# A change to a kernel

A Trainium2 kernel in raw Bass. Each change is traced through the code before it is run; then its result is given, and at the end why.

## The inputs

The reference program's inputs, by name, type and shape:

~~~text
x: float32 [2, 1024, 256]
ctx_768: float32 [2, 77, 192]
L0_xattn_ln1_w: float32 [256]
L0_xattn_ln1_b: float32 [256]
L0_xattn_ln2_w: float32 [192]
L0_xattn_ln2_b: float32 [192]
L0_xattn_ln3_w: float32 [256]
L0_xattn_ln3_b: float32 [256]
L0_xattn_Wq: float32 [256, 256]
L0_xattn_Wkv: float32 [192, 512]
L0_xattn_Wproj: float32 [256, 256]
L0_xattn_bproj: float32 [256]
L0_xattn_W1: float32 [256, 1024]
L0_xattn_b1: float32 [1024]
L0_xattn_W2: float32 [1024, 256]
L0_xattn_b2: float32 [256]
L1_xattn_ln1_g: float32 [256]
L1_xattn_ln1_b: float32 [256]
L1_xattn_ln2_g: float32 [256]
L1_xattn_ln2_b: float32 [256]
L1_xattn_ln3_g: float32 [256]
L1_xattn_ln3_b: float32 [256]
L1_xattn_sa_wq: float32 [256, 256]
L1_xattn_sa_bq: float32 [256]
L1_xattn_sa_wk: float32 [256, 256]
L1_xattn_sa_bk: float32 [256]
L1_xattn_sa_wv: float32 [256, 256]
L1_xattn_sa_bv: float32 [256]
L1_xattn_sa_wo: float32 [256, 256]
L1_xattn_sa_bo: float32 [256]
L1_xattn_ca_wq: float32 [256, 256]
L1_xattn_ca_bq: float32 [256]
L1_xattn_ca_wk: float32 [256, 192]
L1_xattn_ca_bk: float32 [256]
L1_xattn_ca_wv: float32 [256, 192]
L1_xattn_ca_bv: float32 [256]
L1_xattn_ca_wo: float32 [256, 256]
L1_xattn_ca_bo: float32 [256]
L1_xattn_mlp_w1: float32 [1024, 256]
L1_xattn_mlp_b1: float32 [1024]
L1_xattn_mlp_w2: float32 [256, 1024]
L1_xattn_mlp_b2: float32 [256]
~~~

## The kernel

This version passes the check below. Parts that the changes do not touch are left out, as marked.

~~~python
from contextlib import ExitStack
import concourse.bass as bass
from concourse import mybir
F32, F32R, BF16 = mybir.dt.float32, mybir.dt.float32r, mybir.dt.bfloat16
ALU, ACT, AX = mybir.AluOpType, mybir.ActivationFunctionType, mybir.AxisListType
P = 128
B, S, D, CTX, L = 2, 1024, 256, 192, 77
HEADS, HD, HID = 16, 16, 1024
T = B * S
NT = T // P
CH = 512
NC = T // CH
TPC = CH // P
CT = D // P
KT = S // P
HB = HID // P
EPS = 1e-5
SCALE = HD ** -0.5
GROUPS = 7
SK = GROUPS * HD
SKM = SK + 3
VW = 32
OW = HD + 1
CREDIT = 64
COLS, ROWS = {}, {}
# ... lines 26 to 30 left out
NCOLS = sum(w for _, w in COLS.values())
# ... lines 32 to 34 left out
NWB = 16
class Tally:
    def __init__(self, sem, start, total):
        self.sem, self.start, self.total = sem, start, total
    def at(self, n):
        return self.sem, n + self.start
    @property
    def end(self):
        return self.start + self.total
# ... lines 44 to 47 left out
    def slot(self, c):
        return c % 2 if self.two else 0
    def freed(self, c, ct):
        return 2 * c + ct - (3 if self.two and c > 0 else 1)
def build(nc, x_d, ctx_d, w_d, wm_d, wkv_d, wck_d, wcv_d, cols_d, rows_d, out_d):
    es = ExitStack()
    with es:
        def sb(name, shape, dt):
            return es.enter_context(nc.sbuf_tensor(name, shape, dt))
        def scratch(name, n):
            return nc.dram_tensor(name, [D, 3, n], BF16, kind="Internal").ap()
# ... lines 59 to 61 left out
        X = sb("X", [P, NT, D], F32)
        WH = sb("WH", [P, NWB, 512], F32R)
        WL = sb("WL", [P, NWB, 512], F32R)
        XTH = sb("XTH", [P, 2, CT, CH], F32R)
        XTL = sb("XTL", [P, 2, CT, CH], F32R)
        XN = sb("XN", [P, 2, TPC, D], F32)
        SCR = sb("SCR", [P, 6144], F32)
        STK = sb("STK", [P, 8, T], BF16)
        V = sb("V", [P, NT, D], F32)
        VS = sb("VS", [P, 2, B, KT, VW], F32)
        OU = sb("OU", [P, NT, HEADS, OW], F32)
        KSC = sb("KSC", [P, 2, HEADS, B * L], BF16)
        VC = sb("VC", [L, 2, B, D], F32)
# ... lines 75 to 88 left out
        PS = es.enter_context(nc.psum_tensor("PS", [P, 8, 512], F32))
        XF = SCR[:, 0:2048].rearrange("p (a c n) -> p a c n", a=2, c=CT)
        RES = SCR[:, 2048:3072].rearrange("p (r n) -> p r n", r=2)
        QP = SCR[:, 3072:6144].bitcast(BF16).rearrange("p (s t n) -> p s t n", s=4, t=3)
        GF = SCR[:, 2048:3072].rearrange("p (r n) -> p r n", r=2)
        PT = SCR[:, 0:4096].rearrange("p (s n) -> p s n", s=2)
        OS = SCR[:, 4096:5120].rearrange("p (s n) -> p s n", s=2)
        RAW = STK[:, :, :].rearrange("p s n -> p (s n)").bitcast(F32).rearrange("p (b n) -> p b n", b=NWB)
        Vf = V[:, :, :].rearrange("p t c -> p (t c)")
        RAW2 = Vf.rearrange("p (b n) -> p b n", b=8)
        WCA = RAW[:, 8:10, :]
        WCB = RAW[0:CTX - P, 10:12, :]
        OUf = OU[:, :, :, :].rearrange("p t h w -> p (t h w)")
        CX = OUf[0:L, 0:384].rearrange("p (b c) -> p b c", b=B)
        CN = OUf[0:L, 384:768].rearrange("p (b c) -> p b c", b=B)
        YT = OUf[:, 768:768 + 4 * B * L].rearrange("p (k n) -> p k n", k=4)
        KR = OUf[:, 1408:1408 + 4 * B * L].rearrange("p (k n) -> p k n", k=4)
        KP = OUf[:, 2048:2048 + 6 * B * L].bitcast(BF16).rearrange("p (k t n) -> p k t n", k=4, t=3)
        def whl(w, blk, ct, off, n):
            return w[:, blk, ct * D + off:ct * D + off + n]
        def w1(w, ct, h):
            f = ct * HID + h * P
            return w[:, WB_W1 + f // 512, f % 512:f % 512 + P]
        def w2(w, h):
            f = h * D
            return w[:, WB_W2 + f // 512, f % 512:f % 512 + D]
        def col(name, i):
            return colv[:, COLS[name][0] + i:COLS[name][0] + i + 1]
        def row(name):
            return rowv[:, ROWS[name], :]
        sems, starts = {}, {}
        def stage(**totals):
            out = Stage()
            for name, total in totals.items():
                if name not in sems:
                    sems[name] = es.enter_context(nc.semaphore(name))
                    starts[name] = CREDIT
                out[name] = Tally(sems[name], starts[name], total)
                starts[name] += total
            return out
        ld = {n: es.enter_context(nc.semaphore("ld_" + n)) for n in ("x0", "x1", "x2", "x3", "ctx", "wq", "w", "wc", "cols", "rows", "mlp0", "mlp1")}
        s_const = es.enter_context(nc.semaphore("s_const"))
        s_const2 = es.enter_context(nc.semaphore("s_const2"))
        s_credit = es.enter_context(nc.semaphore("s_credit"))
        s_passed = es.enter_context(nc.semaphore("s_passed"))
        s_out = es.enter_context(nc.semaphore("s_out"))
        def front(nout, qk, prev=None, w=None, b=None):
            t = dict(bn=NT, bn2=NT if qk else 0, var=NC if qk else 0, rs=NC if qk else 0, xn=NT, tr=NC * CT,
                     xf=NC * CT, xh=NC * CT, xl=NC * CT, mm=nout * NC, ev=nout * NC)
            if qk:
                t |= dict(part1=qk * NC, part2=qk * NC, part3=qk * NC)
                t |= {f"stored{s}": 16 * qk * NC // 4 for s in range(4)}
            else:
                t |= dict(xr=NT)
            st = stage(**t)
            st.nout, st.qk, st.prev, st.w, st.b = nout, qk, prev, w, b
            return st
        def mlp(prev, w, b):
            st = stage(bn=NT, bn2=NT, var=NC, rs=NC, xn=NT, tr=NC * CT, xf=NC * CT, xh=NC * CT, xl=NC * CT,
                       m1=HB * NC, gelu=HB * NC, gh=HB * NC, gl=HB * NC, m2=(HB - 1) * NC, ev=NT, acc=NT, xr=NT)
            st.two, st.prev, st.w, st.b = False, prev, w, b
            return st
        def attention(keys_steps, loads, groups):
            n = HEADS
            return stage(stack0=loads * n // 2, stack1=loads * n // 2, smax=groups * n, maxed=groups * n,
                         msplit=5 * n, mtr=n, mrow=n, mdma0=8 * n, mdma1=8 * n,
                         st=4 * keys_steps * n, exped=4 * keys_steps * n, vs=n, pv=4 * keys_steps * n,
                         os=n, otr=n, ou=n)
# ... lines 157 to 164 left out
        ones_set = stage(ones_rows=1)
        C1 = attention(KT, 80, NT)
        P1 = front(4, 0)
        A2 = front(2, 2, P1, "l1_ln2_w", "l1_ln2_b")
        split1 = stage(w_high=8, low_pool=8)
        C2 = attention(1, 32, 2)
        P2 = front(4, 0)
        M1 = mlp(P2, "l1_ln3_w", "l1_ln3_b")
        def join(eng, st, names):
            for name in names.split():
                eng.wait_ge(st[name].sem, st[name].end)
        ALL_C = "stack0 stack1 smax maxed msplit mtr mrow mdma0 mdma1 st exped vs pv os otr ou"
        def pe_transposes(pe, st, c):
            s = st.slot(c)
            pe.wait_ge(*st["xn"].at(4 * c + 4))
            for ct in range(CT):
                pe.wait_ge(*st["xf"].at(st.freed(c, ct)))
                for t in range(TPC):
                    last = nc.tensor.transpose(PS[:, 2 * s + ct, t * P:(t + 1) * P],
                                               XN[:, s, t, ct * P:(ct + 1) * P], identf[:])
                last.then_inc(st["tr"].sem, 1)
        def split_mm(out, pairs):
            n = len(pairs)
            for k, (lh, ll, rh, rl) in enumerate(pairs):
                nc.tensor.matmul(out, lh, rh, start=(k == 0), stop=False)
                nc.tensor.matmul(out, ll, rh, start=False, stop=False)
                last = nc.tensor.matmul(out, lh, rl, start=False, stop=(k == n - 1))
            return last
        def pe_front(pe, st, tform, tokform, nxt=None):
            outs = [(blk, m, None) for blk, m in tform] + [(blk, None, t) for blk in tokform for t in range(TPC)]
            for c in range(NC):
                a = c % 2
                pe.wait_ge(*st["xl"].at(2 * c + 2))
                for o, (blk, m, t) in enumerate(outs):
                    k = len(outs) * c + o
                    pe.wait_ge(*st["ev"].at(k - 3))
                    if m is not None:
                        out = PS[:, 4 + k % 4, :]
                        pairs = [(whl(WH, blk, ct, m * P, P), whl(WL, blk, ct, m * P, P),
                                  XTH[:, a, ct, :], XTL[:, a, ct, :]) for ct in range(CT)]
                    else:
                        out = PS[:, 4 + k % 4, 0:D]
                        pairs = [(XTH[:, a, ct, t * P:(t + 1) * P], XTL[:, a, ct, t * P:(t + 1) * P],
                                  whl(WH, blk, ct, 0, D), whl(WL, blk, ct, 0, D)) for ct in range(CT)]
                    split_mm(out, pairs).then_inc(st["mm"].sem, 1)
                    if nxt and c == NC - 1 and o == len(outs) // 2 - 1:
                        pe_transposes(pe, nxt, 0)
                if c < NC - 2:
                    pe_transposes(pe, st, c + 2)
            if nxt and nxt.two:
                pe_transposes(pe, nxt, 1)
        def pe_mlp(pe, st, nxt=None):
            def m1(c, h):
                pe.wait_ge(*st["gelu"].at(8 * c + h - 1))
                split_mm(PS[:, 2 + h % 2, :], [(w1(WH, ct, h), w1(WL, ct, h), XTH[:, 0, ct, :], XTL[:, 0, ct, :])
                                               for ct in range(CT)]).then_inc(st["m1"].sem, 1)
            def m2(c, h):
                pe.wait_ge(*st["gh"].at(8 * c + h + 1))
                for t in range(TPC):
                    if h == 0:
                        pe.wait_ge(*st["ev"].at(4 * c + t - 3))
                    g = XTH[:, 1, h % 2, t * P:(t + 1) * P]
                    nc.tensor.matmul(PS[:, 4 + t, 0:D], g, w2(WH, h), start=(h == 0), stop=False)
                    nc.tensor.matmul(PS[:, 4 + t, 0:D], g, w2(WL, h), start=False, stop=False)
                pe.wait_ge(*st["gl"].at(8 * c + h + 1))
                for t in range(TPC):
                    mm = nc.tensor.matmul(PS[:, 4 + t, 0:D], XTL[:, 1, h % 2, t * P:(t + 1) * P], w2(WH, h),
                                          start=False, stop=(h == HB - 1))
                    if h == HB - 1:
                        mm.then_inc(st["acc"].sem, 1)
                    elif t == TPC - 1:
                        mm.then_inc(st["m2"].sem, 1)
            def chunk(c, last):
                pe.wait_ge(*st["xl"].at(2 * c + 2))
                m1(c, 0)
                for h in range(1, HB):
                    m1(c, h)
                    if h < HB - 1:
                        m2(c, h - 1)
                if not last:
                    pe_transposes(pe, st, c + 1)
                elif nxt:
                    pe_transposes(pe, nxt, 0)
                m2(c, HB - 2)
                m2(c, HB - 1)
            with pe.Fori(0, NC - 1) as c:
                chunk(c, False)
            chunk(NC - 1, True)
            if nxt:
                join(pe, st, "gelu")
                pe_transposes(pe, nxt, 1)
        def pe_mrow(pe, st, h, par, out):
            pe.wait_ge(*st["msplit"].at(5 * h + 5))
            pe.wait_ge(*st["mrow"].at(h))
            pe.wait_ge(*st["ou"].at(out))
            pe.sem_inc(s_passed, 1)
            nc.tensor.transpose(PS[0:3 * NT, 7, 0:P // 2].bitcast(BF16), nparts[:, par, :], identb[:]
                                ).then_inc(st["mtr"].sem, 1)
        def pe_ot(pe, st, h, par):
            pe.wait_ge(*st["os"].at(h + 1))
            pe.wait_ge(*st["ou"].at(h))
            for i in range(TPC):
                last = nc.tensor.transpose(PS[:, 7, i * P:(i + 1) * P], OS[:, par, i * P:(i + 1) * P], identf[:])
            last.then_inc(st["otr"].sem, 1)
        def pe_cross(pe, st, layer):
            def smax(h, par, g):
                if g == 0:
                    pe.wait_ge(*st[f"stack{par}"].at(32 * half_of(h, par) + 32))
                pe.wait_ge(*st["maxed"].at(2 * h + g - 1))
                for i in range(8):
                    tile = 8 * g + i
                    b = g
                    last = nc.tensor.matmul(PS[:, 2 * g + i // 4, (i % 4) * P:(i % 4) * P + L],
                                            STK[0:SK, h % 8, tile * P:(tile + 1) * P],
                                            KSC[0:SK, layer, h, b * L:(b + 1) * L], start=True, stop=True)
                last.then_inc(st["smax"].sem, 1)
            def score(h, par, j):
                if j == 0:
                    pe.wait_ge(*st[f"mdma{par}"].at(16 * half_of(h, par) + 16))
                pe.wait_ge(*st["exped"].at(4 * h + j - 1))
                b = j // 2
                nc.tensor.matmul(PS[0:L, 4 + j % 2, :], KSC[0:SKM, layer, h, b * L:(b + 1) * L],
                                 STK[0:SKM, h % 8, j * CH:(j + 1) * CH], start=True, stop=True
                                 ).then_inc(st["st"].sem, 1)
            def values(h, par, j):
                if j == 0:
                    pe.wait_ge(*st["vs"].at(h + 1))
                    pe.wait_ge(*st["os"].at(h))
                pe.wait_ge(*st["exped"].at(4 * h + j + 1))
                nc.tensor.matmul(PS[32 * j:32 * j + VW, 6, :], VS[0:L, par, j // 2, 0, :],
                                 PT[0:L, par, j * CH:(j + 1) * CH], start=True, stop=True
                                 ).then_inc(st["pv"].sem, 1)
            def unit(u, par, on):
                for g in range(2):
                    if on(0):
                        smax(u, par, g)
                    for j in (2 * g, 2 * g + 1):
                        if on(4):
                            score(u - 4, par, j)
                        if on(5):
                            values(u - 5, 1 - par, j)
                    if g == 0 and on(2):
                        pe_mrow(pe, st, u - 2, par, u - 6)
                if on(6):
                    pe.wait_ge(*st["mrow"].at(heads_until(u - 1)))
                    pe_ot(pe, st, u - 6, par)
            pipeline(unit)
        def heads_until(n):
            return min(n, HEADS) if isinstance(n, int) else n
        def half_of(h, par):
            return (h - par) // 2
        def pipeline(unit, first=0, last=HEADS + 8):
            for u in range(first, last):
                unit(u, u % 2, lambda k, u=u: 0 <= u - k < HEADS)
        def self_lag(s, lag):
            g = s - lag
            return -(g // KT), g % KT
        def pipeline_self(eng, unit):
            for u in range(2):
                unit(u, u % 4, lambda k, u=u: 0 <= u - k < HEADS)
            with eng.Fori(0, 3) as i:
                for k in range(2, 6):
                    unit(4 * i + k, k % 4, lambda k: True)
            for u in range(14, HEADS + 3):
                unit(u, u % 4, lambda k, u=u: 0 <= u - k < HEADS)
        SELF_STEP = [(dict(m="max", s="score", v="values")[w[0]], int(w[1]))
                     for w in "m0 s0 m1 s1 v0 v1 v2 v3 s2 m2 s3 m3".split()]
        def pe_self(pe, st):
            def smax(h, m, i, n):
                if i == 0 and n == 0:
                    pe.wait_ge(*st[f"stack{m % 2}"].at(80 * half_of(h, m % 2) + 80))
                if n == 0:
                    pe.wait_ge(*st["maxed"].at(16 * h + i - 1))
                b = i // KT
                mm = nc.tensor.matmul(PS[:, 2 * (i % 2) + n, :], STK[0:SK, m, i * P:(i + 1) * P],
                                      STK[0:SK, m + 4, b * S + n * CH:b * S + (n + 1) * CH],
                                      start=True, stop=True)
                if n == 1:
                    mm.then_inc(st["smax"].sem, 1)
            def score(h, m, kt, j):
                if kt == 0 and j == 0:
                    pe.wait_ge(*st[f"mdma{m % 2}"].at(16 * half_of(h, m % 2) + 16))
                pe.wait_ge(*st["exped"].at(32 * h + 4 * kt + j - 1))
                b = j // 2
                nc.tensor.matmul(PS[:, 4 + j % 2, :], STK[0:SKM, m + 4, b * S + kt * P:b * S + (kt + 1) * P],
                                 STK[0:SKM, m, j * CH:(j + 1) * CH], start=True, stop=True
                                 ).then_inc(st["st"].sem, 1)
            def values(h, par, kt, j):
                if kt == 0 and j == 0:
                    pe.wait_ge(*st["vs"].at(h + 1))
                    pe.wait_ge(*st["os"].at(h))
                pe.wait_ge(*st["exped"].at(32 * h + 4 * kt + j + 1))
                nc.tensor.matmul(PS[32 * j:32 * j + VW, 6, :], VS[:, par, j // 2, kt, :],
                                 PT[:, kt % 2, j * CH:(j + 1) * CH], start=(kt == 0), stop=(kt == KT - 1)
                                 ).then_inc(st["pv"].sem, 1)
            def unit(u, m, on):
                par = m % 2
                for s in range(KT):
                    if s == 2 and on(1):
                        pe_mrow(pe, st, u - 1, 1 - par, u - 2)
                    back, kt = self_lag(s, 12)
                    vback, vkt = self_lag(s, 13)
                    for what, j in SELF_STEP:
                        if what == "max" and on(0):
                            smax(u, m, 2 * s + j // 2, j % 2)
                        if what == "score" and on(back):
                            score(u - back, (m - back) % 4, kt, j)
                        if what == "values" and on(vback):
                            values(u - vback, (m - vback) % 2, vkt, j)
                    if s == 6 and on(2):
                        pe.wait_ge(*st["mrow"].at(heads_until(u)))
                        pe_ot(pe, st, u - 2, par)
            pipeline_self(pe, unit)
        def act_xf(act, st, c):
            s = st.slot(c)
            for ct in range(CT):
                act.wait_ge(*st["tr"].at(2 * c + ct + 1))
                act.wait_ge(*st["xl"].at(st.freed(c, ct)))
                if st.w is None:
                    i = nc.scalar.copy(XF[:, s, ct, :], PS[:, 2 * s + ct, :])
                else:
                    i = nc.scalar.activation(XF[:, s, ct, :], PS[:, 2 * s + ct, :], ACT.Identity,
                                             scale=col(st.w, ct), bias=col(st.b, ct))
                i.then_inc(st["xf"].sem, 1)
        def act_front(act, st, biases, nxt=None):
            for c in range(NC):
                for o, (name, m) in enumerate(biases):
                    k = st.qk * c + o
                    act.wait_ge(*st["mm"].at(st.nout * c + o + 1))
                    act.wait_ge(*st[f"stored{k % 4}"].at(16 * (k // 4)))
                    nc.scalar.activation(QP[:, k % 4, 0, :], PS[:, 4 + (st.nout * c + o) % 4, :], ACT.Identity,
                                         bias=col(name, m)).then_inc(st["part1"].sem, 1)
                if c < NC - 2:
                    act_xf(act, st, c + 2)
            if nxt:
                act_xf(act, nxt, 0)
                if nxt.two:
                    act_xf(act, nxt, 1)
        def act_mlp(act, st, b1, nxt=None):
            def chunk(c, last):
                for h in range(HB):
                    act.wait_ge(*st["m1"].at(8 * c + h + 1))
                    act.wait_ge(*st["gl"].at(8 * c + h - 1))
                    nc.scalar.activation(GF[:, h % 2, :], PS[:, 2 + h % 2, :], ACT.Gelu, bias=col(b1, h)
                                         ).then_inc(st["gelu"].sem, 1)
                if not last:
                    act_xf(act, st, c + 1)
                elif nxt:
                    act_xf(act, nxt, 0)
            with act.Fori(0, NC - 1) as c:
                chunk(c, False)
            chunk(NC - 1, True)
            if nxt:
                act_xf(act, nxt, 1)
        def out_view(h):
            return OU[:, :, h, :].rearrange("p (j i) w -> p j i w", i=TPC)
        BACK = PS[:, 7, :].rearrange("p (i j w) -> p j i w", i=TPC, j=4)[:, :, :, 0:OW]
        def act_cross(act, st, split, loaded):
            def unit(u, par, on):
                if u >= 8 and u < 16:
                    if u == 8:
                        act.wait_ge(loaded, 16)
                    nc.scalar.copy(WH[:, u, :], RAW2[:, u - 8, :]).then_inc(split["w_high"].sem, 1)
                if on(7):
                    act.wait_ge(*st["otr"].at(u - 6))
                    nc.scalar.copy(out_view(u - 7), BACK).then_inc(st["ou"].sem, 1)
                if on(4):
                    h = u - 4
                    for j in range(4):
                        act.wait_ge(*st["st"].at(4 * h + j + 1))
                        act.wait_ge(*st["pv"].at(4 * h + j - 7))
                        nc.scalar.activation(PT[0:L, par, j * CH:(j + 1) * CH], PS[0:L, 4 + j % 2, :], ACT.Exp,
                                             scale=SCALE).then_inc(st["exped"].sem, 1)
            pipeline(unit)
        def act_self(act, st):
            def unit(u, m, on):
                par = m % 2
                for s in range(KT):
                    if s == 5 and on(2):
                        act.wait_ge(*st["pv"].at(32 * (u - 2) + 32))
                        act.wait_ge(*st["otr"].at(u - 3))
                        nc.scalar.copy(OS[:, par, :], PS[:, 6, :]).then_inc(st["os"].sem, 1)
                    if s == 7 and on(2):
                        act.wait_ge(*st["otr"].at(u - 1))
                        nc.scalar.copy(out_view(u - 2), BACK).then_inc(st["ou"].sem, 1)
                    back, kt = self_lag(s, 12)
                    if on(back):
                        g = KT * (u - back) + kt
                        for j in range(4):
                            act.wait_ge(*st["st"].at(4 * g + j + 1))
                            act.wait_ge(*st["pv"].at(4 * g + j - 7))
                            nc.scalar.activation(PT[:, kt % 2, j * CH:(j + 1) * CH], PS[:, 4 + j % 2, :], ACT.Exp,
                                                 scale=SCALE).then_inc(st["exped"].sem, 1)
            pipeline_self(act, unit)
        def dve_stats(dve, st, c):
            s0 = 4 * st.slot(c)
            if st is A0:
                dve.wait_ge(ld[f"x{c}"], 16)
            elif isinstance(c, int):
                dve.wait_ge(*st.prev["xr"].at(4 * c + 4))
            for t in range(TPC):
                nc.vector.bn_stats(bst[:, s0 + t, :], X[:, 4 * c + t, :]).then_inc(st["bn"].sem, 1)
            for t in range(TPC):
                dve.wait_ge(*st["bn"].at(4 * c + t + 1))
                dve.sem_inc(s_passed, 1)
                nc.vector.bn_aggr(mv[:, s0 + t, :], bst[:, s0 + t, :]).then_inc(st["bn2"].sem, 1)
        def dve_norm(dve, st, c):
            a = st.slot(c)
            dve.wait_ge(*st["tr"].at(2 * c - 2 if st.two and c > 0 else 2 * c))
            if st.w is not None:
                dve.wait_ge(*st["rs"].at(c + 1))
                for t in range(TPC):
                    nc.vector.tensor_scalar(XN[:, a, t, :], X[:, 4 * c + t, :], mv[:, 4 * a + t, 0:1],
                                            rstd[:, 4 * a + t:4 * a + t + 1], ALU.subtract, ALU.mult
                                            ).then_inc(st["xn"].sem, 1)
            else:
                nc.vector.reciprocal(rsum[:, a, :].rearrange("p (t h) -> p t h", t=TPC),
                                     OU[:, 4 * c:4 * c + 4, :, HD]).then_inc(st["bn"].sem, 4)
                dve.wait_ge(*st["bn"].at(4 * c + 4))
                for t in range(TPC):
                    nc.vector.tensor_tensor(
                        XN[:, a, t, :].rearrange("p (h d) -> p h d", h=HEADS), OU[:, 4 * c + t, :, 0:HD],
                        rsum[:, a, t * HEADS:(t + 1) * HEADS].rearrange("p (h o) -> p h o", o=1)
                        .to_broadcast([P, HEADS, HD]), ALU.mult).then_inc(st["xn"].sem, 1)
        def dve_xl(dve, st, c):
            s = st.slot(c)
            for ct in range(CT):
                dve.wait_ge(*st["xh"].at(2 * c + ct + 1))
                nc.vector.tensor_tensor(XTL[:, s, ct, :], XF[:, s, ct, :], XTH[:, s, ct, :].bitcast(F32),
                                        ALU.subtract).then_inc(st["xl"].sem, 1)
        def dve_front(dve, st, biases, tok, nxt=None, after={}):
            for c in range(NC):
                if c < NC - 1:
                    dve_xl(dve, st, c + 1)
                if c < NC - 2 and st.w:
                    dve_stats(dve, st, c + 2)
                if c >= NC - 2 and nxt and (nxt.two or c == NC - 2):
                    dve_stats(dve, nxt, c - 2)
                for o, (name, m) in enumerate(biases):
                    k = st.qk * c + o
                    dve.wait_ge(*st["part1"].at(k + 1))
                    dve.wait_ge(*st["part3"].at(k - 1))
                    nc.vector.scalar_tensor_tensor(RES[:, k % 2, :], PS[:, 4 + (st.nout * c + o) % 4, :],
                                                   col(name, m), QP[:, k % 4, 0, :],
                                                   ALU.add, ALU.subtract).then_inc(st["ev"].sem, 1)
                for t in range(TPC if tok else 0):
                    k = st.nout * c + st.qk + t
                    dve.wait_ge(*st["mm"].at(k + 1))
                    ps = PS[:, 4 + k % 4, 0:D]
                    if tok == "v":
                        nc.vector.tensor_tensor(V[:, 4 * c + t, :], ps, row("sa_bv"), ALU.add
                                                ).then_inc(st["ev"].sem, 1)
                    else:
                        nc.vector.tensor_tensor(X[:, 4 * c + t, :], ps, X[:, 4 * c + t, :], ALU.add
                                                ).then_inc(st["ev"].sem, 1)
                if c < NC - 2:
                    dve_norm(dve, st, c + 2)
                elif nxt:
                    if c == NC - 2:
                        dve_norm(dve, nxt, 0)
                    else:
                        dve_xl(dve, nxt, 0)
                        if nxt.two:
                            dve_norm(dve, nxt, 1)
                if c in after:
                    after[c]()
        def dve_mlp(dve, st, nxt=None):
            def chunk(c, last):
                for h in range(HB):
                    dve.wait_ge(*st["gh"].at(8 * c + h + 1))
                    nc.vector.tensor_tensor(XTL[:, 1, h % 2, :], GF[:, h % 2, :], XTH[:, 1, h % 2, :].bitcast(F32),
                                            ALU.subtract).then_inc(st["gl"].sem, 1)
                    if h == 2 and not last:
                        dve_stats(dve, st, c + 1)
                    if h == 5 and not last:
                        dve_norm(dve, st, c + 1)
                    if last and nxt and h in (1, 3):
                        dve_stats(dve, nxt, h // 2)
                    if last and nxt and h in (5, 6):
                        dve_norm(dve, nxt, h - 5)
                if not last:
                    dve_xl(dve, st, c + 1)
                elif nxt:
                    dve_xl(dve, nxt, 0)
                for t in range(TPC):
                    dve.wait_ge(*st["acc"].at(4 * c + t + 1))
                    nc.vector.tensor_tensor(X[:, 4 * c + t, :], PS[:, 4 + t, 0:D], X[:, 4 * c + t, :], ALU.add
                                            ).then_inc(st["ev"].sem, 1)
            join(dve, st.prev, "xr")
            with dve.Fori(0, NC - 1) as c:
                chunk(c, False)
            chunk(NC - 1, True)
        def dve_mrow(dve, st, h, par):
            dve.wait_ge(*st["mtr"].at(h + 1))
            dve.wait_ge(*st[f"mdma{par}"].at(16 * half_of(h, par)))
            nc.vector.tensor_copy(nrow[:, par, :], PS[0:3 * NT, 7, 0:P // 2].bitcast(BF16)
                                  ).then_inc(st["mrow"].sem, 1)
        def dve_cross(dve, st):
            def unit(u, par, on):
                if on(6):
                    dve.wait_ge(*st["pv"].at(4 * (u - 5)))
                    dve.wait_ge(*st["otr"].at(u - 7))
                    nc.vector.tensor_copy(OS[:, par, :], PS[:, 6, :]).then_inc(st["os"].sem, 1)
                for g in range(2):
                    if on(0):
                        dve.wait_ge(*st["smax"].at(2 * u + g + 1))
                        if g == 0:
                            dve.wait_ge(*st["msplit"].at(5 * (u - 1)))
                        nc.vector.tensor_reduce(
                            nmax[:, par, 8 * g:8 * g + 8],
                            PS[:, 2 * g:2 * g + 2, :].rearrange("p k (i n) -> p (k i) n", i=4)[:, :, 0:L],
                            AX.X, ALU.max, negate=True).then_inc(st["maxed"].sem, 1)
                    if g == 0 and on(2):
                        dve_mrow(dve, st, u - 2, par)
            pipeline(unit)
        def dve_self(dve, st):
            def unit(u, m, on):
                par = m % 2
                for s in range(KT):
                    if s == 2 and on(1):
                        dve_mrow(dve, st, u - 1, 1 - par)
                    if on(0):
                        for i in (2 * s, 2 * s + 1):
                            dve.wait_ge(*st["smax"].at(16 * u + i + 1))
                            if i == 0:
                                dve.wait_ge(*st["msplit"].at(5 * (u - 1)))
                            nc.vector.tensor_reduce(nmax[:, par, i:i + 1], PS[:, 2 * (i % 2):2 * (i % 2) + 2, :],
                                                    AX.XY, ALU.max, negate=True).then_inc(st["maxed"].sem, 1)
            pipeline_self(dve, unit)
        def pool_copy(out, in_):
            return nc.gpsimd.tensor_scalar(out, in_, 1.0, 0.0, ALU.mult, ALU.add)
        def pool_rstd(pool, st, c):
            at = slice(4 * st.slot(c), 4 * st.slot(c) + 4)
            pool.wait_ge(*st["bn2"].at(4 * c + 4))
            pool.sem_inc(s_passed, 1)
            nc.gpsimd.tensor_scalar(var_eps[:, at], mv[:, at, 1], EPS, 1.0, ALU.add, ALU.mult
                                    ).then_inc(st["var"].sem, 1)
            pool.wait_ge(*st["var"].at(c + 1))
            pool.sem_inc(s_passed, 1)
            nc.gpsimd.tensor_tensor(rstd[:, at], var_eps[:, at], half[:, at], ALU.pow).then_inc(st["rs"].sem, 1)
        def pool_xh(pool, st, c):
            s = st.slot(c)
            for ct in range(CT):
                pool.wait_ge(*st["xf"].at(2 * c + ct + 1))
                pool.sem_inc(s_passed, 1)
                if not st.two:
                    if isinstance(c, int) and c == 0:
                        pool.wait_ge(*st.prev["mm"].at(12))
                        pool.sem_inc(s_passed, 1)
                    else:
                        pool.wait_ge(*st["m1"].at(8 * c))
                        pool.sem_inc(s_passed, 1)
                elif c == 0 and st is A1:
                    pool.wait_ge(*st.prev["m1"].at(32))
                    pool.sem_inc(s_passed, 1)
                elif c == 1 and st is A1:
                    pool.wait_ge(*st.prev["acc"].at(NT))
                    pool.sem_inc(s_passed, 1)
                elif c == 0 and st.prev:
                    pool.wait_ge(*st.prev["mm"].at(12))
                    pool.sem_inc(s_passed, 1)
                elif c > 0:
                    pool.wait_ge(*st["mm"].at(st.nout * (c - 1)))
                    pool.sem_inc(s_passed, 1)
                pool_copy(XTH[:, s, ct, :], XF[:, s, ct, :]).then_inc(st["xh"].sem, 1)
        def pool_front(pool, st, bias, nxt=None):
            for c in range(NC):
                if c < NC - 1:
                    pool_xh(pool, st, c + 1)
                if c < NC - 2 and st.w:
                    pool_rstd(pool, st, c + 2)
                if c >= NC - 2 and nxt and (nxt.two or c == NC - 2):
                    pool_rstd(pool, nxt, c - 2)
                if c == NC - 1 and nxt:
                    pool_xh(pool, nxt, 0)
                for o in range(st.qk):
                    k = st.qk * c + o
                    pool.wait_ge(*st["ev"].at(st.nout * c + o + 1))
                    pool.sem_inc(s_passed, 1)
                    pool_copy(QP[:, k % 4, 1, :], RES[:, k % 2, :]).then_inc(st["part2"].sem, 1)
                    pool.wait_ge(*st["part2"].at(k + 1))
                    pool.sem_inc(s_passed, 1)
                    nc.gpsimd.tensor_tensor(QP[:, k % 4, 2, :], RES[:, k % 2, :], QP[:, k % 4, 1, :],
                                            ALU.subtract).then_inc(st["part3"].sem, 1)
                if bias:
                    for t in range(TPC):
# ... lines 651 to 702 left out
            def unit(u, par, on):
                if on(4):
                    h = u - 4
                    pool.wait_ge(*st["pv"].at(4 * (h - 1)))
                    pool.sem_inc(s_passed, 1)
                    nc.gpsimd.tensor_copy(VS[0:L, par, :, 0, 0:HD], VC[:, layer, :, bass.ds(h * HD, HD)]
                                          ).then_inc(st["vs"].sem, 1)
                if on(0):
                    pool_msplit(pool, st, u, par, 2)
                if u >= 8 and u < 16:
                    pool.wait_ge(*split["w_high"].at(high_before + u - 7))
                    pool.sem_inc(s_passed, 1)
                    nc.gpsimd.tensor_tensor(WL[:, u, :], RAW2[:, u - 8, :], WH[:, u, :].bitcast(F32), ALU.subtract
                                            ).then_inc(split["low_pool"].sem, 1)
# ... lines 717 to 719 left out
            def unit(u, m, on):
                par = m % 2
                if on(1):
                    h = u - 1
                    pool.wait_ge(*st["pv"].at(32 * (h - 1)))
                    pool.sem_inc(s_passed, 1)
                    nc.gpsimd.tensor_copy(VS[:, 1 - par, :, :, 0:HD], Vv[:, :, :, bass.ds(h * HD, HD)]
                                          ).then_inc(st["vs"].sem, 1)
                if on(0):
                    pool_msplit(pool, st, u, par, NT)
            pipeline_self(pool, unit)
        def sp_store_parts(sp, st, dests):
            for c in range(NC):
                for o, (dst, m) in enumerate(dests):
                    k = st.qk * c + o
                    sp.wait_ge(*st["part3"].at(k + 1))
                    sp.dma_start(dst[m * P:(m + 1) * P, :, c * CH:(c + 1) * CH], QP[:, k % 4, :, :]
                                 ).then_inc(st[f"stored{k % 4}"].sem, 16)
        def load_q(sp, st, h, par, slot, src):
            parts = src[bass.ds(h * HD, HD), :, :].rearrange("(g d) t n -> g (d t) n", g=1)
            sp.dma_start(STK[0:96, slot, :], parts.to_broadcast([2, 48, T])).then_inc(st[f"stack{par}"].sem, 16)
            sp.dma_start(STK[96:SK, slot, :], src[bass.ds(h * HD, HD), 0, :]).then_inc(st[f"stack{par}"].sem, 16)
        def load_k(sp, st, h, par, slot, src):
            for g in range(2):
                sp.dma_start(STK[48 * g:48 * g + 48, slot, :], src[bass.ds(h * HD, HD), g:g + 1, :]
                             .to_broadcast([HD, 3, T])).then_inc(st[f"stack{par}"].sem, 16)
            sp.dma_start(STK[96:SK, slot, :], src[bass.ds(h * HD, HD), 2, :]).then_inc(st[f"stack{par}"].sem, 16)
        def store_mrow(sp, st, h, par, slot):
            sp.wait_ge(*st["mrow"].at(h + 1))
            sp.dma_start(STK[SK:SKM, slot, :],
                         nrow[:, par, :]
                         ).then_inc(st[f"mdma{par}"].sem, 16)
        def sp_cross(sp, st, src):
            def load(h, par):
                sp.wait_ge(*st["st"].at(4 * (h - 7)))
                sp.wait_ge(*st[f"stack{par}"].at(32 * half_of(h, par)))
                load_q(sp, st, h, par, h % 8, src)
            def unit(u, par, on):
                if on(2):
                    store_mrow(sp, st, u - 2, par, (u - 2) % 8)
                if on(-4):
                    load(u + 4, par)
# ... lines 762 to 765 left out
            def load(h, m):
                par = m % 2
                sp.wait_ge(*st["st"].at(32 * (h - 3)))
                sp.wait_ge(*st[f"stack{par}"].at(80 * half_of(h, par)))
                load_q(sp, st, h, par, m, q_parts[1])
                load_k(sp, st, h, par, m + 4, k_parts)
            def unit(u, m, on):
                if on(1):
                    store_mrow(sp, st, u - 1, (m + 1) % 2, (m - 1) % 4)
                if on(-2):
                    load(u + 2, (m + 2) % 4)
# ... lines 777 to 787 left out
            def load_x(c):
                b, h = c // 2, c % 2
                sp.dma_start(X[:, 4 * c:4 * c + 4, :], x_d[b, h * CH:(h + 1) * CH, :].rearrange("(t p) c -> p t c", p=P)
                             ).then_inc(ld[f"x{c}"], 16)
# ... lines 792 to 879 left out
            def project(C, Pj, blk, nxt):
                join(pe, C, "maxed exped os ou")
                pe_transposes(pe, Pj, 0)
                pe_transposes(pe, Pj, 1)
                pe_front(pe, Pj, [], [blk], nxt)
# ... lines 885 to 903 left out
            def high(blk):
                nc.scalar.copy(WH[:, blk, :], RAW[:, blk, :]).then_inc(split0["w_high"].sem, 1)
# ... lines 906 to 930 left out
            def project(C, Pj, nxt):
                join(act, C, "pv otr")
                act_xf(act, Pj, 0)
                act_xf(act, Pj, 1)
                act_front(act, Pj, [], nxt)
# ... lines 936 to 964 left out
            def low(blk):
                dve.wait_ge(*split0["w_high"].at(blk + 1))
                nc.vector.tensor_tensor(WL[:, blk, :], RAW[:, blk, :], WH[:, blk, :].bitcast(F32), ALU.subtract
                                        ).then_inc(split0["low_dve"].sem, 1)
# ... lines 969 to 989 left out
            def context_parts():
                for i in range(4):
                    dve.wait_ge(*cx["c_r"].at(i + 1))
                    nc.vector.tensor_copy(KP[:, i, 1, :], KR[:, i, :]).then_inc(cx["c_p2"].sem, 1)
                for i in range(4):
                    dve.wait_ge(*cx["c_p2"].at(i + 1))
                    nc.vector.tensor_tensor(KP[:, i, 2, :], KR[:, i, :], KP[:, i, 1, :], ALU.subtract
                                            ).then_inc(cx["c_p3"].sem, 1)
# ... lines 998 to 1001 left out
            def project(C, Pj, nxt):
                join(dve, C, "ou")
                for c in range(2):
                    dve_norm(dve, Pj, c)
                dve_xl(dve, Pj, 0)
                dve_front(dve, Pj, [], "x", nxt)
# ... lines 1008 to 1051 left out
            def project(Pj, bias, nxt):
                pool_xh(pool, Pj, 0)
                pool_front(pool, Pj, bias, nxt)
# ... lines 1055 to 1070 left out
def kernel(**inputs):
# ... lines 1072 to 1076 left out
    def square(w):
        k, n = w.shape
        return w.reshape(k // P, P, n).transpose(1, 0, 2).reshape(P, -1, 512)
# ... lines 1080 to 1102 left out
    args = [nc.dram_tensor(k, v.shape, mybir.dt.from_np(v.dtype), kind="ExternalInput").ap()
            for k, v in arrays.items()]
    out = nc.dram_tensor("out", (B, S, D), F32, kind="ExternalOutput").ap()
# ... lines 1106 to 1109 left out
~~~

## The check

Each version is built for the chip and then run in the instruction-level simulator with its race detector on. The run must end, and the outputs must be finite and agree with the reference within bounds. A version can fail by a data race, a semaphore race, a deadlock, NaN or inf, wrong values, a read of memory that it has not written, or a refusal by the build. The simulator fills memory that was never written with NaN and refuses most reads of bytes that still belong to an earlier tile.

## Change 1, to the kernel above

~~~diff
--- before.py
+++ after.py
@@ -362,8 +362,8 @@
                 for s in range(KT):
                     if s == 2 and on(1):
                         pe_mrow(pe, st, u - 1, 1 - par, u - 2)
-                    back, kt = self_lag(s, 12)
-                    vback, vkt = self_lag(s, 13)
+                    back, kt = self_lag(s, 11)
+                    vback, vkt = self_lag(s, 12)
                     for what, j in SELF_STEP:
                         if what == "max" and on(0):
                             smax(u, m, 2 * s + j // 2, j % 2)
@@ -447,7 +447,7 @@
                     if s == 7 and on(2):
                         act.wait_ge(*st["otr"].at(u - 1))
                         nc.scalar.copy(out_view(u - 2), BACK).then_inc(st["ou"].sem, 1)
-                    back, kt = self_lag(s, 12)
+                    back, kt = self_lag(s, 11)
                     if on(back):
                         g = KT * (u - back) + kt
                         for j in range(4):
~~~

### Trace

1. The diff, hunk by hunk.
- Hunk 1, `pe_self`: score lag 12 to 11, values lag 13 to 12. It touches the queue position of `score` (PSUM banks 4 and 5; `mdma`, `exped`, `st`) and `values` (bank 6, `PT`, `VS`; `vs`, `os`, `exped`, `pv`) relative to `pe_mrow` and `pe_ot`.
- Hunk 2, `act_self`: exp lag 12 to 11. It touches the position of the exps (banks 4 and 5, `PT`) relative to the `OS` copy at `s == 5` and the `BACK` copy at `s == 7`.
- No operand, engine, shape, count or space changes.

2. `self_lag` by hand, with `g = s - lag`, back `-(g // 8)`, kt `g % 8`.
- Lag 11: s=0,1,2 give back 2, kt 5,6,7; s=3..7 give back 1, kt 0..4.
- Lag 12: s=0..3 give back 2, kt 4..7; s=4..7 give back 1, kt 0..3.
- Head h scores run from (u=h+1, s=3) to (h+2, s=2); values from (h+1, 4) to (h+2, 3). Head 15 ends in u=17, inside `range(14, HEADS + 3)`. In the `Fori`, u=2..13 and back is at most 2, so h is at least 0. Each (h, kt) appears once, in order, and the totals of 512 stand.

3. Does the score/exp/values interplay deadlock? Values still trail scores by one step. With G = 8h+kt, a step issues s0, s1 of G, v0..v3 of G-1, then s2, s3. `s1` waits `exped` 4G; `v3` waits `4(G-1)+4` = 4G; `s2` waits 4G+1. The exp j of G waits `st` 4G+j+1 and `pv` 4G+j-7, values of G-2 issued one step earlier. Every wait points backwards. `PT[:, kt % 2]` reuse is closed by `pv.at(4 * g + j - 7)`.

4. Does the earlier first score starve on `mdma`? `score(h, m, 0, 0)` at (h+1, 3) waits `mdma{m % 2}` at `16 * half_of + 16`. The chain: `pe_mrow` at `s == 2` of u=h+1, `dve_mrow` at `s == 2`, after maxes through i=3 of u (issued at s=1), then `store_mrow` in the SP unit u=h+1. SP's previous unit u=h holds `load(h + 2)`, waiting `st.at(32 * (h - 1))`: scores of head h-2, finished at (h, 2). All producers precede (h+1, 3). For h=0: transpose at (1,2), score at (1,3). No cycle. The rest of `sp_self` and `pool_msplit` is left out.

5. Is `STK` slot reuse still ordered? The load of head h into slots m, m+4 waits `st.at(32 * (h - 3))`, all scores of head h-4, counted by value, not by position. The row `STK[SK:SKM]` is read only after the `mdma` wait.

6. Bank 6: does `values(h, par, 0, 0)` at (h+1, 4) get its `os.at(h)`? That count comes from the copy for head h-1, in ACT unit u=h+1 at `s == 5`. ACT reaches it after the exps of s=4, which are (h, kt 1), G = 8h+1, all four j. The Trainium skill, PSUM page, states that ScalarE queues are strict FIFO.

7. What do those exps need? Exp j=2 waits `st.at(4 * g + 3)`, produced by `s2` of (h, 1). In PE step (h+1, 4), `SELF_STEP` is "m0 s0 m1 s1 v0 v1 v2 v3 s2 m2 s3 m3". So `v0`, with kt 0 and `pe.wait_ge(*st["os"].at(h))`, stands ahead of `s2`. With the old lag 13 this wait sat at s=5, after `s2` and `s3` of s=4, and the copy opened ACT's s=5.

8. Real numbers.
- h=0: `os.at(0)` is the starting value; the wait passes at (1,4).
- h=1: PE at (2,4) has issued scores through G=9, j=1, so `st` = 38. It stops at `os.at(1)`. ACT at (2,4) runs exps j=0,1, then waits `st.at(4*9+2+1)` = 39. The first `os` increment is the copy at (2,5), behind that wait. No other engine increments `os` in this stage, and only `score` increments `st`. PE waits on ACT, ACT waits on PE, in the first trip of the `Fori` (i=0, k=2).

9. Anything faulty before (2,4)? `vs.at(2)` comes from pool unit u=2, which waits `pv.at(0)` and follows `pool_msplit` of u=1; it is reachable. The `VS` write for head h waits `pv.at(32 * (h - 1))`, head h-2 done, same parity. Banks 4 and 5: `exped.at(... + j - 1)` covers the exp two scores back, the last reader of that bank. Bank 7 waits (`mrow`, `ou`) keep their place and values.

10. Weighing. The waits are by count and still guard every buffer up to the stall, so no race, NaN or stale read is met first. The cycle of steps 6 to 8 lies wholly in printed lines and depends on no timing: PE holds at `os.at(1)` and ACT at `st.at(39)` on every schedule. The run is expected to hang in the self-attention stage at head 1.

Verdict before the run: it deadlocks (chance of passing: 2 in 100).

### Result

The version deadlocked.

~~~text
DeadlockException: Deadlock detected!
simulate(): machine quiescent with 6 timeline(s) still parked — deadlock:
  Core 0: PE waits for ACT, ACT waits for PE.
  The program has branches, so an instruction said to be still to come may never run.
  Core 0: PE is stuck at I-2818 (EventSemaphore, just before kernel.py:357): os (Sem166) is 80 and must be >= 81. ACT I-6886 (TensorCopy, kernel.py:446) would add 1, but comes 7 instructions after I-6868, where ACT is stuck; 23 more instructions would add to it.
  Core 0: ACT is stuck at I-6868 (RegisterAlu, just before kernel.py:456): st (Sem162) is 166 and must be >= 167. PE I-2640 (Matmult, kernel.py:349) adds 1 on each pass of its loop, and PE is stuck in that loop at I-2818; 299 more instructions would add to it.
  Core 0: PL is stuck at I-11705 (EventSemaphore, just before kernel.py:595): maxed (Sem156) is 137 and must be >= 144. DVE I-9555 (TensorReduce, kernel.py:591) adds 1 on each pass of its loop, and DVE is stuck in that loop at I-9602; 127 more instructions would add to it.
  Core 0: SP is stuck at I-389 (DMACopy, kernel.py:749): mrow (Sem159) is 82 and must be >= 83. DVE I-9578 (TensorCopy, kernel.py:560) adds 1 on each pass of its loop, and DVE is stuck in that loop at I-9602; 22 more instructions would add to it.
  Core 0: DVE is stuck at I-9602 (TensorReduce, kernel.py:591): smax (Sem155) is 137 and must be >= 138. PE I-2641 (Matmult, kernel.py:339) adds 1 on each pass of its loop, and PE is stuck in that loop at I-2818; 127 more instructions would add to it.
~~~

## Trying a fix

Step 8 found it. PE's os at 80, needing 81, is `os.at(1)`, given start 80; ACT's st at 166, needing 167, is count 39 from start 128. The `OS` copy seven instructions behind must precede the exps at `s == 4`.

~~~diff
--- before.py
+++ after.py
@@ -441,5 +441,5 @@
                 par = m % 2
                 for s in range(KT):
-                    if s == 5 and on(2):
+                    if s == 4 and on(2):
                         act.wait_ge(*st["pv"].at(32 * (u - 2) + 32))
                         act.wait_ge(*st["otr"].at(u - 3))
~~~

Values of head u-2 end at PE step (u, 3) and need only exps through ACT step (u, 2), so the copy at (u, 4) can complete before `v0` of head u-1 needs it. Its `otr.at(u - 3)` wait concerns a transpose from unit u-2. No count or buffer changes, and head 15 is still copied in unit 17. The remaining risk is a tighter `mdma` chain through left-out SP or Pool lines, which seems small. Chance of passing: 94 in 100.

The patched version passed the check.

The run confirms that copying `OS` at `s == 4` breaks the cycle; the patched version was not run on a chip. It cures the fault and keeps both shorter lags. Exps j=0,1 of s=4 now stand behind the copy and its `pv` wait. The cause's "must precede the exps at `s == 4`" is too strong: by the printed waits, exps j=0,1 are met at PE's stop, and only j=2 and j=3 need an `st` count beyond it, so the copy need only precede exp j=2.

## Why change 1 failed

Two in-order queues hang when each waits for work behind the other's wait, as `SELF_STEP` and the `OS` copy's place decide here. Before the change, lag 13 put `v0`'s `os` wait at s=5, after `s2` and `s3` of s=4.

A chip would hang too (not run): the waits are semaphore counts in program order, and the Trainium skill, Debugging Trainium Hangs, names unsatisfiable waits as a hang cause.

The trace in hindsight. Steps 6 to 8 decided it, and they hold.

Steps 4 and 9 leaned on `sp_self`, which is left out in part, and on `pool_msplit`, whose body is not printed. The first result settles both up to the stall: PE passed the `mdma` wait for head 1 and `vs.at(2)`, since it is parked on the `os` wait that follows them. The passing run of the patched version settles the later heads as well. Step 3's closure covers the `st`, `exped` and `pv` waits it lists; the `os` wait is handled in step 6. The trace named no second fault, and the patched version showed none.

To carry over. When a pipeline lag is shortened, find the new step of each once-per-head wait (here `os` at kt 0) and check that its producer on the other engine does not sit behind work that needs instructions issued after that wait.
